# Rescheduled first, end and last rounds of the two-block attention pipeline: value-product placement and second-block tile timing

A Trainium2 kernel in raw Bass, reviewed for correctness before it was run.

## The reference

~~~python
import numpy as np
import jax
import jax.numpy as jnp
def _softmax(x, axis=-1):
    return jax.nn.softmax(x, axis=axis)
def _gelu(x):
    return jax.nn.gelu(x, approximate=True)
def _silu(x):
    return jax.nn.silu(x)
def _sigmoid(x):
    return jax.nn.sigmoid(x)
def _layernorm(x, axis=-1, eps=1e-05):
    m = jnp.mean(x, axis=axis, keepdims=True)
    v = jnp.var(x, axis=axis, keepdims=True)
    return (x - m) / jnp.sqrt(v + eps)
def _scatter_add(tgt, idx, src, axis=0):
    return tgt.at[idx].add(src)
def _segment_sum(src, seg, n):
    return jax.ops.segment_sum(src, seg, n)
kernel_name = 'mk_conv_seq_d2_conv_nchw256_r2_d65dff'
def setup_inputs(seed: int=0):
    np.random.seed(seed)
    _w = jnp.asarray
    def _rec_inputs():
        import jax
        import jax.numpy as jnp
        _gk = jax.random.key(seed)
        x = -0.0002928 + 1 * jax.random.normal(jax.random.fold_in(_gk, 1), (16, 128, 32, 32), jnp.float32)
        return x
    x = _rec_inputs()
    def _L0_conv_setup():
        import jax, jax.numpy as jnp
        import numpy as np
        from math import sqrt
        DIM = 128
        HEADS = 4
        GROUPS = min(DIM // 4, 32)
        EPS = 1e-06
        def _group_norm(x, scale, bias):
            B, C, H, W = x.shape
            xg = x.reshape(B, GROUPS, C // GROUPS, H, W)
            mean = xg.mean(axis=(2, 3, 4), keepdims=True)
            var = xg.var(axis=(2, 3, 4), keepdims=True)
            xg = (xg - mean) * jax.lax.rsqrt(var + EPS)
            x = xg.reshape(B, C, H, W)
            return x * scale[None, :, None, None] + bias[None, :, None, None]
        def _lin_ch(x, W, b):
            return jnp.einsum('bchw,cd->bdhw', x, W) + b[None, :, None, None]
        key = jax.random.key(seed)
        ks = jax.random.split(key, 10)
        B, C, H, W = (16, DIM, 32, 32)
        x = jax.random.normal(ks[0], (B, C, H, W), dtype=jnp.float32)
        s = 1.0 / sqrt(C)
        inp = {'x': x, 'gn_scale': jnp.ones((C,), jnp.float32), 'gn_bias': jnp.zeros((C,), jnp.float32), 'Wq': jax.random.normal(ks[1], (C, C), jnp.float32) * s, 'bq': jnp.zeros((C,), jnp.float32), 'Wk': jax.random.normal(ks[2], (C, C), jnp.float32) * s, 'bk': jnp.zeros((C,), jnp.float32), 'Wv': jax.random.normal(ks[3], (C, C), jnp.float32) * s, 'bv': jnp.zeros((C,), jnp.float32), 'Wp': jax.random.normal(ks[4], (C, C), jnp.float32) * s, 'bp': jnp.zeros((C,), jnp.float32)}
        return inp
    _L0_conv_all = _L0_conv_setup()
    _L0_conv_in = {k: v for k, v in _L0_conv_all.items() if k in ('gn_scale', 'gn_bias', 'Wq', 'bq', 'Wk', 'bk', 'Wv', 'bv', 'Wp', 'bp')}
    del _L0_conv_all
    def _L1_conv_setup():
        import jax, jax.numpy as jnp
        import numpy as np
        NUM_GROUPS = 8
        EPS = 1e-05
        def _group_norm(x, w, b):
            B, C, H, W = x.shape
            g = NUM_GROUPS
            xg = x.reshape(B, g, C // g, H, W)
            mean = jnp.mean(xg, axis=(2, 3, 4), keepdims=True)
            var = jnp.var(xg, axis=(2, 3, 4), keepdims=True)
            xn = (xg - mean) * jax.lax.rsqrt(var + EPS)
            xn = xn.reshape(B, C, H, W)
            return xn * w[None, :, None, None] + b[None, :, None, None]
        key = jax.random.key(seed)
        ks = jax.random.split(key, 4)
        B, C, H, W = (4, 128, 32, 32)
        x = jax.random.normal(ks[0], (B, C, H, W), dtype=jnp.float32)
        gn_w = jnp.ones((C,), dtype=jnp.float32)
        gn_b = jnp.zeros((C,), dtype=jnp.float32)
        qkv_w = jax.random.normal(ks[1], (3 * C, C), dtype=jnp.float32) * (1.0 / np.sqrt(C))
        qkv_b = jnp.zeros((3 * C,), dtype=jnp.float32)
        proj_w = jax.random.normal(ks[2], (C, C), dtype=jnp.float32) * (1.0 / np.sqrt(C))
        proj_b = jnp.zeros((C,), dtype=jnp.float32)
        return {'x': x, 'gn_w': gn_w, 'gn_b': gn_b, 'qkv_w': qkv_w, 'qkv_b': qkv_b, 'proj_w': proj_w, 'proj_b': proj_b}
    _L1_conv_all = _L1_conv_setup()
    _L1_conv_in = {k: v for k, v in _L1_conv_all.items() if k in ('gn_w', 'gn_b', 'qkv_w', 'qkv_b', 'proj_w', 'proj_b')}
    del _L1_conv_all
    return {'x': x, 'L0_conv_gn_scale': _L0_conv_in['gn_scale'], 'L0_conv_gn_bias': _L0_conv_in['gn_bias'], 'L0_conv_Wq': _L0_conv_in['Wq'], 'L0_conv_bq': _L0_conv_in['bq'], 'L0_conv_Wk': _L0_conv_in['Wk'], 'L0_conv_bk': _L0_conv_in['bk'], 'L0_conv_Wv': _L0_conv_in['Wv'], 'L0_conv_bv': _L0_conv_in['bv'], 'L0_conv_Wp': _L0_conv_in['Wp'], 'L0_conv_bp': _L0_conv_in['bp'], 'L1_conv_gn_w': _L1_conv_in['gn_w'], 'L1_conv_gn_b': _L1_conv_in['gn_b'], 'L1_conv_qkv_w': _L1_conv_in['qkv_w'], 'L1_conv_qkv_b': _L1_conv_in['qkv_b'], 'L1_conv_proj_w': _L1_conv_in['proj_w'], 'L1_conv_proj_b': _L1_conv_in['proj_b']}
def reference(x, L0_conv_gn_scale, L0_conv_gn_bias, L0_conv_Wq, L0_conv_bq, L0_conv_Wk, L0_conv_bk, L0_conv_Wv, L0_conv_bv, L0_conv_Wp, L0_conv_bp, L1_conv_gn_w, L1_conv_gn_b, L1_conv_qkv_w, L1_conv_qkv_b, L1_conv_proj_w, L1_conv_proj_b):
    import jax
    import jax.numpy as jnp
    def _L0_conv_ref(x, gn_scale, gn_bias, Wq, bq, Wk, bk, Wv, bv, Wp, bp):
        import jax, jax.numpy as jnp
        import numpy as np
        from math import sqrt
        DIM = 128
        HEADS = 4
        GROUPS = min(DIM // 4, 32)
        EPS = 1e-06
        def _group_norm(x, scale, bias):
            B, C, H, W = x.shape
            xg = x.reshape(B, GROUPS, C // GROUPS, H, W)
            mean = xg.mean(axis=(2, 3, 4), keepdims=True)
            var = xg.var(axis=(2, 3, 4), keepdims=True)
            xg = (xg - mean) * jax.lax.rsqrt(var + EPS)
            x = xg.reshape(B, C, H, W)
            return x * scale[None, :, None, None] + bias[None, :, None, None]
        def _lin_ch(x, W, b):
            return jnp.einsum('bchw,cd->bdhw', x, W) + b[None, :, None, None]
        B, C, H, W = x.shape
        dh = C // HEADS
        _x = _group_norm(x, gn_scale, gn_bias)
        q = _lin_ch(_x, Wq, bq).reshape(B, HEADS, dh, H, W)
        k = _lin_ch(_x, Wk, bk).reshape(B, HEADS, dh, H, W)
        v = _lin_ch(_x, Wv, bv).reshape(B, HEADS, dh, H, W)
        scores = jnp.einsum('bhdxy,bhdij->bhxyij', q, k) / sqrt(C)
        scores = scores.reshape(B, HEADS, H, W, H * W)
        weights = jax.nn.softmax(scores, axis=-1).reshape(B, HEADS, H, W, H, W)
        h = jnp.einsum('bhxyij,bhdij->bhdxy', weights, v).reshape(B, C, H, W)
        h = _lin_ch(h, Wp, bp)
        ret = (x + h) / sqrt(2.0)
        return ret
    def _L1_conv_ref(x, gn_w, gn_b, qkv_w, qkv_b, proj_w, proj_b):
        import jax, jax.numpy as jnp
        import numpy as np
        NUM_GROUPS = 8
        EPS = 1e-05
        def _group_norm(x, w, b):
            B, C, H, W = x.shape
            g = NUM_GROUPS
            xg = x.reshape(B, g, C // g, H, W)
            mean = jnp.mean(xg, axis=(2, 3, 4), keepdims=True)
            var = jnp.var(xg, axis=(2, 3, 4), keepdims=True)
            xn = (xg - mean) * jax.lax.rsqrt(var + EPS)
            xn = xn.reshape(B, C, H, W)
            return xn * w[None, :, None, None] + b[None, :, None, None]
        B, C, H, W = x.shape
        N = H * W
        h = _group_norm(x, gn_w, gn_b)
        h_flat = h.reshape(B, C, N).transpose(0, 2, 1)
        qkv = jnp.einsum('bnc,oc->bno', h_flat, qkv_w) + qkv_b
        q, k, v = jnp.split(qkv, 3, axis=-1)
        scale = 1.0 / jnp.sqrt(jnp.asarray(C, dtype=x.dtype))
        scores = jnp.einsum('bnc,bmc->bnm', q, k) * scale
        attn = jax.nn.softmax(scores, axis=-1)
        out = jnp.einsum('bnm,bmc->bnc', attn, v)
        out = jnp.einsum('bnc,oc->bno', out, proj_w) + proj_b
        out = out.transpose(0, 2, 1).reshape(B, C, H, W)
        return out + x
    def _gn(v, G=32, eps=1e-05):
        B_, C_, H_, W_ = v.shape
        g = v.reshape(B_, G, C_ // G, H_, W_)
        m = jnp.mean(g, axis=(2, 3, 4), keepdims=True)
        s = jnp.var(g, axis=(2, 3, 4), keepdims=True)
        return ((g - m) / jnp.sqrt(s + eps)).reshape(v.shape)
    def _ln_c(v, eps=1e-06):
        m = jnp.mean(v, axis=1, keepdims=True)
        s = jnp.var(v, axis=1, keepdims=True)
        return (v - m) / jnp.sqrt(s + eps)
    def _ln_t(v, eps=1e-05):
        m = jnp.mean(v, axis=-1, keepdims=True)
        s = jnp.var(v, axis=-1, keepdims=True)
        return (v - m) / jnp.sqrt(s + eps)
    def _to_tokens(v):
        B_, C_, H_, W_ = v.shape
        return v.reshape(B_, C_, H_ * W_).transpose(0, 2, 1)
    def _from_tokens(t, like):
        B_, C_, H_, W_ = like.shape
        return t.transpose(0, 2, 1).reshape(B_, C_, H_, W_)
    x = _L0_conv_ref(x, L0_conv_gn_scale, L0_conv_gn_bias, L0_conv_Wq, L0_conv_bq, L0_conv_Wk, L0_conv_bk, L0_conv_Wv, L0_conv_bv, L0_conv_Wp, L0_conv_bp)
    x = _L1_conv_ref(x, L1_conv_gn_w, L1_conv_gn_b, L1_conv_qkv_w, L1_conv_qkv_b, L1_conv_proj_w, L1_conv_proj_b)
    return x
_drawn_inputs = setup_inputs
def setup_inputs(seed=0):
    import zlib
    import numpy as np
    out = dict(_drawn_inputs(seed))
    spreads = {'L0_conv_gn_scale': (1.0, 0.6),
     'L0_conv_gn_bias': (0.0, 0.1),
     'L0_conv_bq': (0.0, 0.8),
     'L0_conv_bk': (0.0, 0.8),
     'L0_conv_bv': (0.0, 0.1),
     'L0_conv_bp': (0.0, 0.1),
     'L1_conv_gn_w': (1.0, 0.2),
     'L1_conv_gn_b': (0.0, 0.1),
     'L1_conv_qkv_b': (0.0, 0.1),
     'L1_conv_proj_b': (0.0, 0.1)}
    factors = {}
    for name, (base, spread) in spreads.items():
        noise = np.random.default_rng([zlib.crc32(name.encode()), seed]).standard_normal(out[name].shape)
        drawn = base * np.exp(spread * noise) if base else spread * noise
        out[name] = jnp.asarray(drawn.astype(out[name].dtype))
    for name, factor in factors.items():
        out[name] = (out[name] * factor).astype(out[name].dtype)
    return out
~~~

## The kernel before

This version passed the check below.

Parts that the change does not touch are left out, as marked.

~~~python
from contextlib import ExitStack
import math
import concourse.bass as bass
from concourse import mybir
F32 = mybir.dt.float32
F32R = mybir.dt.float32r
ALU = mybir.AluOpType
ACT = mybir.ActivationFunctionType
AX = mybir.AxisListType
C = 128
N = 1024
HALF = 512
KT = N // C
HEADS = 4
DH = C // HEADS
SPLIT = 3 * DH
STEPS = 2 * KT
NVEC = 12
RING = 4
SCALE = 1.0 / math.sqrt(C)
EPS = (1e-6, 1e-5)
WQ, WK, WV, WP = range(4)
GAMMA, BETA, BQ, BK, BV, BP = range(6)
GAPS = 4 * STEPS
MAXES = 2 * KT * HEADS
FIRST = MAXES // 2
def folded(pieces):
    out = []
    for name, arg, offset, *at in pieces:
        for back in range(4):
            here = [g - GAPS * back if g is not None and g // GAPS == back else None for g in at]
            if any(g is not None for g in here):
                out.append((name, arg, offset - back, *here))
    return out
TILE_GAPS, TILE_FIRST = 8, 41
def tile_pieces(t, first):
    return [("score1", (t, 0), 0, first, None, None),
            ("score1", (t, 1), 0, first + 1, None, None),
            ("max1", t, 0, None, None, first + 1),
            ("exp1", t, 0, None, first + 1, None),
            ("rinv", t, 0, None, None, first + 3),
            ("turn", t, 0, first + 3, first + 3, None),
            ("pv1a", t, 0, first + 5, first + 6, None),
            ("pv1b", t, 0, first + 6, None, None)]
BLOCK1 = [(p[0], p[1], -1) + p[3:] for t in range(KT) for p in tile_pieces(t, TILE_FIRST + TILE_GAPS * t)] + [
    ("out", 0, -1, GAPS + 13, None, GAPS + 13), ("out", 1, -1, GAPS + 42, None, GAPS + 43),
]
VALUES = [("pv", n, 0, 8 * n + 11, None, None) for n in range(STEPS // 2)]
MAX_EARLY = (
    19, 25, 27, 27, 28, 35, 36, 36, 38, 43, 44, 47, 51, 53, 53, 57, 59, 60, 64, 65, 66, 67, 67, 68, 69, 71, 76, 77,
    78, 81, 82, 83, 86, 87,
)
MAX_LATE = (
    19, 24, 25, 28, 29, 30, 31, 31, 33, 34, 41, 44, 45, 47, 48, 50, 51, 54, 55, 59, 60, 62, 62, 67, 68, 69, 73, 73,
    74, 79,
)
MAX_AT = sorted([(g, 0) for g in MAX_EARLY] + [(g, 1) for g in MAX_LATE])
EARLY_MAX = [("max", n, 1, g, None, g) for n, (g, late) in enumerate(MAX_AT) if not late]
LATE_MAX = [("max", n, 1, g, None, g) for n, (g, late) in enumerate(MAX_AT) if late]
SHIFTS = [
    ("gather", 0, 1, None, None, 55), ("shift", 0, 1, 58, None, 58), ("gather", 1, 1, None, None, GAPS + 24),
    ("shift", 1, 1, GAPS + 28, None, GAPS + 28),
]
NEXT0 = [
    ("stats0", 0, 2, None, None, 40), ("mean0", 0, 2, 46, None, 46), ("var0", 0, 2, 49, None, 49),
    ("affine0", 0, 2, None, None, 61), ("norm0", 0, 2, None, GAPS + 1, None),
    ("q0", 0, 2, GAPS + 5, GAPS + 5, GAPS + 5), ("q0", 1, 2, GAPS + 5, GAPS + 5, GAPS + 5),
    ("k0", 0, 2, GAPS + 6, GAPS + 6, GAPS + 8), ("k0", 1, 2, GAPS + 7, GAPS + 7, GAPS + 8),
    ("v0", 0, 2, GAPS + 11, GAPS + 11, None), ("v0", 1, 2, GAPS + 20, GAPS + 20, None),
]
CHAIN = [
    ("save", 0, 0, None, 34, None), ("sums", 0, 0, 45, 45, None), ("recip", (0, 0), 0, None, None, 49),
    ("recip", (0, 1), 0, None, None, 52), ("recip", (0, 2), 0, None, None, 54), ("recip", (0, 3), 0, None, None, 57),
    ("proj", 0, 0, 61, None, 61), ("stats1", 0, 0, None, None, 62), ("save", 1, 0, None, GAPS + 2, None),
    ("sums", 1, 0, GAPS + 7, GAPS + 7, None), ("recip", (1, 0), 0, None, None, GAPS + 10),
    ("recip", (1, 1), 0, None, None, GAPS + 11), ("recip", (1, 2), 0, None, None, GAPS + 15),
    ("recip", (1, 3), 0, None, None, GAPS + 15), ("proj", 1, 0, GAPS + 19, None, GAPS + 19),
    ("stats1", 1, 0, None, None, GAPS + 20), ("mean1", 0, 0, GAPS + 22, None, GAPS + 22),
    ("var1", 0, 0, GAPS + 23, None, GAPS + 24), ("affine1", 0, 0, None, None, GAPS + 27),
    ("norm1", 0, 0, None, GAPS + 31, None), ("q1", 0, 0, GAPS + 36, GAPS + 36, GAPS + 37),
    ("q1", 1, 0, GAPS + 36, GAPS + 36, GAPS + 37), ("k1", 0, 0, GAPS + 38, GAPS + 38, GAPS + 39),
    ("k1", 1, 0, GAPS + 38, GAPS + 38, GAPS + 39), ("v1", 0, 0, GAPS + 40, GAPS + 40, None),
    ("v1", 1, 0, GAPS + 41, GAPS + 41, None),
]
ROUND = folded(EARLY_MAX + BLOCK1 + VALUES + CHAIN + NEXT0 + SHIFTS + LATE_MAX)
ADD_THEN = {
    2: (("scale", 1, -1),), 4: (("form", 0, 0),), 6: (("rstd", 1, -1),), 20: (("rstd", 0, 2), ("scale", 0, 0),),
}
HEAD = [
    ("norm0", 0, 0, None, 0, None), ("stats0", 0, 1, None, None, 0),
    ("q0", 0, 0, 1, 1, 1), ("k0", 0, 0, 2, 2, 2), ("mean0", 0, 1, 3, None, 3), ("k0", 1, 0, 4, 4, 4),
    ("q0", 1, 0, 5, 5, 5), ("var0", 0, 1, 6, None, 6),
] + [("max", n, 0, 10 + n, None, 10 + n) for n in range(FIRST)] + [
    ("v0", 0, 0, 18, 18, None), ("v0", 1, 0, 19, 19, None), ("affine0", 0, 1, None, None, 20),
    ("gather", 0, 0, None, None, 10 + FIRST), ("shift", 0, 0, 11 + FIRST, None, 11 + FIRST)]
HEAD_GAPS = 12 + FIRST
FIRST_MAX = [*range(4), *(g for g in range(10, 24) for _ in range(2))]
ROUND_FIRST = [p for p in ROUND if (p[0] not in ("max", "gather", "shift") or p[2]) and p[:3] != ("pv", 0, 0)] + [
    ("pv", 0, 0, 8, None, None)] + [
    ("max", FIRST + n, 0, g, None, g) for n, g in enumerate(FIRST_MAX)] + [
    ("gather", 1, 0, None, None, 24), ("shift", 1, 0, 25, None, 25)]
END_AT = {(KT - 5 + n, -2): g for n, g in enumerate((1, 9, 18, 27, 36))}
END_AT.update({(0, -1): 46, (1, -1): 55})
def end_tile_pieces(t, offset, first):
    return [("score1", (t, 0), offset, first, None, None), ("score1", (t, 1), offset, first + 1, None, None),
            ("max1", t, offset, None, None, first + 1), ("exp1", t, offset, None, first + 1, None),
            ("rinv", t, offset, None, None, first + 3), ("turn", t, offset, first + 4, first + 4, None),
            ("pv1a", t, offset, first + 7, first + 8, None), ("pv1b", t, offset, first + 8, None, None)]
TILE_PIECES = ("score1", "max1", "exp1", "rinv", "turn", "pv1a", "pv1b")
END_PIECES = [("out", 1, -2, 45, None, 45), ("pv", 0, 0, 8, None, None)] + [
    (name, arg, -1, g, g, g) for name, arg, g in (("q1", 0, 38), ("q1", 1, 38), ("k1", 0, 40), ("k1", 1, 40))] + [
    ("v1", 0, -1, 45, 45, None), ("v1", 1, -1, 45, 45, None)]
ROUND_END = [p for p in ROUND if p[0] not in TILE_PIECES and p[:3] not in [q[:3] for q in END_PIECES]] + [
    p for (t, offset), first in END_AT.items() for p in end_tile_pieces(t, offset, first)] + END_PIECES
DIRECT = 2
LAST_TILE, LAST_FIRST, LAST_SPACE = 2, 3, 4
def last_tile_pieces(t, offset, first):
    return [("score1", (t, 0), offset, first, None, None), ("score1", (t, 1), offset, first, None, None),
            ("max1", t, offset, None, None, first), ("exp1", t, offset, None, first + 1, None),
            ("rinv", t, offset, None, None, first + 2), ("turn", t, offset, first + 5, first + 5, None),
            ("pv1a", t, offset, first + 10, first + 10, None), ("pv1b", t, offset, first + 10, None, None)]
def tile_of(piece):
    return piece[1][0] if piece[0] == "score1" else piece[1]
LAST_TILES = [(t, -2) for t in range(LAST_TILE, KT)] + [(t, -1) for t in range(KT)]
LAST_AT = {tile: LAST_FIRST + LAST_SPACE * n for n, tile in enumerate(LAST_TILES)}
LAST_BLOCK1 = [p for tile in LAST_TILES for p in last_tile_pieces(*tile, LAST_AT[tile])]
LAST_CHAIN = [
    ("save", 1, -1, None, 4, None), ("sums", 1, -1, 4, 4, None), ("recip", (1, 0), -1, None, None, 5),
    ("recip", (1, 1), -1, None, None, 5), ("recip", (1, 2), -1, None, None, 8), ("recip", (1, 3), -1, None, None, 8),
    ("proj", 1, -1, 14, None, 14), ("stats1", 1, -1, None, None, 14),
    ("mean1", 0, -1, 16, None, 15), ("var1", 0, -1, 17, None, 16), ("affine1", 0, -1, None, None, 17),
    ("norm1", 0, -1, None, 18, None),
    ("q1", 0, -1, 22, 22, 22), ("q1", 1, -1, 22, 22, 22), ("k1", 0, -1, 24, 24, 24), ("k1", 1, -1, 24, 24, 24),
    ("v1", 0, -1, 34, 34, None), ("v1", 1, -1, 34, 34, None),
]
ROUND_LAST = [p for p in folded(VALUES) if p[2] == -1] + LAST_CHAIN + LAST_BLOCK1 + [
    ("out", 0, -2, LAST_AT[3, -2] + 11, None, LAST_AT[3, -2] + 11),
    ("out", 1, -2, LAST_AT[KT - 1, -2] + 11, None, LAST_AT[KT - 1, -2] + 11),
    ("out", 0, -1, LAST_AT[3, -1] + 11, None, LAST_AT[3, -1] + 11),
    ("out", 1, -1, LAST_AT[KT - 1, -1] + 11, None, LAST_AT[KT - 1, -1] + 11),
]
LAST_GAPS = LAST_AT[KT - 1, -1] + 12
PE, SC, VE = 3, 4, 5
BANKED = {"max": VE, "q0": VE, "k0": VE, "q1": VE, "k1": VE, "v0": SC, "v1": SC, "mean0": VE, "var0": VE, "mean1": VE,
          "var1": VE, "shift": VE, "sums": SC, "proj": VE, "out": VE}
IN_ACC = ("q0", "k0", "q1", "k1")
def rounds_of(images):
    return [("head", 0, HEAD_GAPS)] + [("round", i, GAPS if i < images else LAST_GAPS) for i in range(images + 1)]
def pieces_of(kind, i, engine, gap, images):
    table = (HEAD if kind == "head" else ROUND_FIRST if i == 0 else ROUND_END if i == images - 1
             else ROUND_LAST if i == images else ROUND)
    return [(p[0], p[1], i + p[2]) for p in table if p[engine] == gap and 0 <= i + p[2] < images]
def all_pieces(engine, images):
    out, before = [], 0
    for kind, i, gaps in rounds_of(images):
        out += [(piece, before + gap) for gap in range(gaps) for piece in pieces_of(kind, i, engine, gap, images)]
        before += gaps
    return out
def in_head(piece):
    return head_maximum(piece) or (piece[2] == 0 and piece[0] in ("q0", "k0", "v0"))
def head_maximum(piece):
    return piece[0] == "max" and piece[2] == 0 and piece[1] < FIRST
BANKS = 5
FIRST_PIECES = [(("mean0", 0, 0), -1), (("var0", 0, 0), -1)]
def bank_uses(images):
    back = {VE: dict(all_pieces(VE, images)), SC: dict(all_pieces(SC, images))}
    uses, counts, last, free = {}, [[0, 0] for _ in range(BANKS)], [None] * BANKS, [(-1, 0)] * BANKS
    for piece, _ in FIRST_PIECES + all_pieces(PE, images):
        if piece[0] in BANKED:
            shared = (0, 1, 3, 4) if in_head(piece) else (0, 1)
            in_acc = piece[0] in IN_ACC and piece[1] == 0 and piece != ("k0", 0, 0)
            b = 2 if in_acc else min(shared, key=lambda n: free[n])
            uses[piece] = (b, sum(counts[b]), counts[b][0], counts[b][1], last[b])
            last[b] = BANKED[piece[0]]
            free[b] = (back[last[b]].get(piece, -1), len(uses))
            counts[b][0 if last[b] == VE else 1] += 1
    return uses
def bass_two_attention_blocks(nc, x, weights, vectors, constants, out):
    images = x.shape[0]
    x_dram = x.rearrange("b c h w -> b c (h w)")
    out_dram = out.rearrange("b c h w -> b c (h w)")
    uses = bank_uses(images)
    TWO_SETS = KT * (images - 2) + LAST_TILE
    def bank_of(piece):
        return uses[piece][0]
    def filled(piece):
        return uses[piece][1] + 1
    def given_back(piece):
        return uses[piece][2 if BANKED[piece[0]] == VE else 3] + 1
    def tile_set(j, t):
        return (t - LAST_TILE) % 2 if KT * j + t >= TWO_SETS else 0
    def tiles_before(j, t):
        T = KT * j + t
        return T if T <= TWO_SETS else T - 1
    def block_of(i, half, kt):
        return i * 2 * (KT - 1) + half * (KT - 1) + kt - 1
    def ring_slot(i, half, kt):
        return block_of(i, half, kt) % RING
    with ExitStack() as ctx:
        def sb(name, shape, dt=F32):
            return ctx.enter_context(nc.sbuf_tensor(name, shape, dt))
        def ps(name, shape, dt=F32):
            return ctx.enter_context(nc.psum_tensor(name, shape, dt))
        def sem(name):
            return ctx.enter_context(nc.semaphore(name))
        wts = sb("wts", [C, 8, C])
        vecs = sb("vecs", [C, NVEC])
        consts = sb("consts", [C, 3, C])
        wq_scaled = sb("wq_scaled", [C, 2, C])
        bq_scaled = sb("bq_scaled", [C, 2])
        wp_scaled = sb("wp_scaled", [C, C])
        wv_turned = sb("wv_turned", [C, C])
        wv_proj = sb("wv_proj", [C, C])
        proj_bias = sb("proj_bias", [C, 2])
        ones = sb("ones", [C, DH])
        minus_half = sb("minus_half", [C, 1])
        xin = sb("xin", [C, N])
        x1 = sb("x1", [C, 3, N])
        xh = sb("xh", [C, N])
        part = [sb(n, [C, N], F32R) for n in ("q_hi", "q_lo", "k_hi", "k_lo")]
        part1 = [sb(n, [C, N], F32R) for n in ("q1_hi", "q1_lo", "k1_hi", "k1_lo")]
        qs = sb("q_stack", [C, 3, HEADS, HALF], F32R)
        ks = sb("k_stack", [C, 2, HEADS, N], F32R)
        v0 = sb("v0", [C, 2, KT, C])
        v1 = sb("v1", [C, KT, C])
        probs = sb("probs", [C, RING, HEADS, HALF])
        sum0 = sb("sum0", [C, 2, HEADS, HALF])
        probs1 = sb("probs1", [C, N])
        turned = sb("turned", [C, N])
        mixed1 = sb("mixed1", [C, KT, C])
        mix = sb("mix", [C, N])
        rb = sb("rb", [C, N])
        halfmax = sb("halfmax", [C, HEADS, KT, 2])
        rowmax = sb("rowmax", [C, 2, HEADS * KT // 2])
        neg = sb("neg", [HEADS * KT // 2, C], F32R)
        negmax = sb("negmax", [C, KT])
        rowsum = sb("rowsum", [C, KT])
        rowinv = sb("rowinv", [C, KT])
        stats = [sb(f"stats{b}", [C, 2, 6]) for b in range(2)]
        mv = [sb(f"mv{b}", [C, 2]) for b in range(2)]
        gn = [sb(f"gn{b}", [C, 7]) for b in range(2)]
        DIFF, NEGMEAN, VARIN, VAREPS, RSTD, GAIN, OFFSET = range(7)
        parts_dram = nc.dram_tensor("parts_dram", (4, C, N), F32).ap()
# ... lines 244 to 257 left out
        GN_STEPS = 5
# ... lines 259 to 265 left out
        STACK_DMAS = 3
# ... lines 267 to 272 left out
        ADDS = 2 * (KT - 1)
# ... lines 274 to 285 left out
        PREP_PE, PREP_VE = 4, 9
# ... lines 287 to 318 left out
        def _(sp):
# ... lines 320 to 325 left out
            def put_parts(i):
                for n, which in enumerate(("q0", "k0")):
                    sp.wait_ge(hi_done[0], max(hi_count(0, n, half, i) for half in range(2)))
                    sp.dma_start(parts_dram[2 * n], part[2 * n][:, :].bitcast(F32)).then_inc(parts_out[n], 16)
# ... lines 330 to 332 left out
            def stack_queries(i, half):
                sp.wait_ge(parts_out[0], 32 * (i + 1))
                if 2 * i + half >= 3:
                    sp.wait_ge(score_full, 4 * KT * (2 * i + half - 2) + (half == 0))
                for group, k in enumerate((0, 1, 0)):
                    sp.dma_start(qs[DH * group:DH * (group + 1), q_half(i, half), :, :].bitcast(F32),
                                 parts_dram[k][:, halves(half)].rearrange("(h r) n -> r h n", h=HEADS)).then_inc(
                                     stacked_q[half], 16)
            def stack_keys(i, half):
                sp.wait_ge(parts_out[1], 32 * (i + 1))
                for group, k in enumerate((2, 2, 3)):
                    sp.dma_start(ks[DH * group:DH * (group + 1), i % 2, :, halves(half)].bitcast(F32),
                                 parts_dram[k][:, halves(half)].rearrange("(h r) n -> r h n", h=HEADS)).then_inc(
# ... lines 346 to 364 left out
            for i in range(images):
# ... lines 366 to 377 left out
                if i >= 2:
                    store(i - 2, 1)
                if i >= 2 and has0(i + 1):
                    sp.wait_ge(stored, 32 * (i - 1))
                    sp.dma_start(x1[:, (i + 1) % 3, :], x_dram[i + 1]).then_inc(x1_loaded, 16)
# ... lines 383 to 389 left out
        def _(pool):
# ... lines 391 to 423 left out
            for i in range(images):
                for n in range(2 * ADDS - (2 * DIRECT if i == images - 1 else 0)):
                    half, kt, two = n // ADDS, n // 2 % (KT - 1) + 1, n % 2
                    add(i, half, kt, two)
                    for piece, arg, offset in ADD_THEN.get(n, ()):
                        if has0(i + offset):
                            if piece == "form":
                                form_x1(i + offset)
                            elif piece == "scale":
                                scale(arg, i + offset)
                            else:
                                rstd(arg, i + offset)
            scale(1, images - 1)
            rstd(1, images - 1)
        @block.scalar
        def _(act):
            def exp(i, index):
                n, h = divmod(index, 4)
                half, kt = divmod(n, KT)
                if h == 0 and kt == 0:
                    if i:
                        piece = ("sums", half, i - 1)
                        act.wait_ge(bank_full[bank_of(piece)], filled(piece))
                elif h == 0 and block_of(i, half, kt) >= RING:
                    before = block_of(i, half, kt) - RING
                    bi, rest = divmod(before, 2 * (KT - 1))
# ... lines 450 to 480 left out
            def norm(b, i):
                act.wait_ge(affine_done[b], i + 1)
                if b == 0 and i == 1:
                    act.wait_ge(xin_loaded, 16 * (i + 1))
                before = ("v1", 1, i - 3) if b == 0 else ("v0", 1, min(i + 2, images - 1))
                if before[2] >= 0:
                    act.wait_ge(bank_full[bank_of(before)], filled(before))
# ... lines 488 to 493 left out
            def high(b, which, half, i):
                piece = ("qk"[which] + str(b), half, i)
                p = bank_of(piece)
                act.wait_ge(bank_full[p], filled(piece))
                if (which, half) == (0, 0) and i and b == 0:
                    if i == 1:
                        act.wait_ge(rowmax_done, 1)
                    for stacked in (*stacked_q, *stacked_k):
                        act.wait_ge(stacked, 16 * STACK_DMAS * i)
                elif (which, half) == (0, 0) and i:
                    act.wait_ge(score1_full, 2 * KT * i)
                bias = bq_scaled[:, b:b + 1] if which == 0 else vec(b, BK)
                act.activation((part, part1)[b][2 * which][:, halves(half)], banks[p][:, :], ACT.Identity,
                               bias=bias).then_inc(hi_done[b], 1)
            def value(b, half, i):
                piece = (f"v{b}", half, i)
                p = bank_of(piece)
                act.wait_ge(bank_full[p], filled(piece))
                if b == 0 and half == 0 and i >= 2:
                    act.wait_ge(pv_done, STEPS * (i - 1))
                if b == 1 and half == 0 and i:
                    act.wait_ge(pv1_done, KT * i)
                dst = v0[:, i % 2, :, :] if b == 0 else v1[:, :, :]
                act.copy(dst[:, 4 * half:4 * half + 4, :].rearrange("p t n -> p (t n)"),
                         banks[p][:, :]).then_inc(bank_free[p][SC], 1)
# ... lines 519 to 530 left out
            for kind, i, gaps in rounds_of(images):
                for gap in range(gaps):
                    if kind == "round" and has0(i):
                        exp(i, gap)
                    for name, arg, img in pieces_of(kind, i, SC, gap, images):
                        if name == "turn":
                            evict(img, arg)
                        elif name == "pv1a":
                            oevict(img, arg)
                        elif name == "exp1":
                            exp1(img, arg)
                        elif name == "save":
                            save(img, arg)
                        elif name in ("norm0", "norm1"):
                            norm(int(name[-1]), img)
                        elif name in ("q0", "q1", "k0", "k1"):
                            high(int(name[-1]), "qk".index(name[0]), arg, img)
                        elif name in ("v0", "v1"):
                            value(int(name[-1]), arg, img)
                        elif name == "sums":
                            row_sums(img, arg)
        @block.vector
        def _(dve):
# ... lines 554 to 663 left out
            for kind, i, gaps in rounds_of(images):
                for gap in range(gaps):
                    for name, arg, img in pieces_of(kind, i, VE, gap, images):
# ... lines 667 to 675 left out
                        elif name in ("var0", "var1"):
                            group_var(int(name[-1]), img)
                        elif name in ("affine0", "affine1"):
                            affine(int(name[-1]), img)
                        elif name in ("q0", "q1", "k0", "k1"):
                            low(int(name[-1]), "qk".index(name[0]), arg, img)
                        elif name == "gather":
# ... lines 683 to 696 left out
        def _(pe):
            def score(i, index):
                n, h = divmod(index, 4)
                half, kt = divmod(n, KT)
                if i == 0 and index == 0:
                    pe.wait_ge(prep_pool, 3)
                if kt == 0 and h == 0:
                    pe.wait_ge(shift_loaded, 16 * (2 * i + half + 1))
                    pe.wait_ge(stacked_q[half], 16 * STACK_DMAS * (i + 1))
# ... lines 706 to 709 left out
                pe.matmul(score_bank(i, index), ks[0:SPLIT + 1, i % 2, h, tile(kt)],
                          qs[0:SPLIT + 1, q_half(i, half), h, :], start=True, stop=True).then_inc(score_full, 1)
            def pv(i, n):
                half, kt = divmod(n, KT)
                if n == 0:
                    piece = ("v0", 1, i)
                    pe.wait_ge(bank_free[bank_of(piece)][SC], given_back(piece))
                if kt == 0:
                    if 2 * i + half:
                        pe.wait_ge(saved, 2 * i + half)
                    piece = ("k0", 0, i + 1) if half == 0 else ("k1", 0, i - 1)
                    if has0(piece[2]):
                        pe.wait_ge(bank_free[2][VE], given_back(piece))
                pe.wait_ge(exp_done, 4 * (STEPS * i + n + 1))
                for h in range(HEADS):
                    src = sum0[:, half, h, :] if kt == 0 else probs[:, ring_slot(i, half, kt), h, :]
                    mm = pe.matmul(acc[head(h), :], v0[:, i % 2, kt, head(h)], src, start=kt == 0, stop=kt == KT - 1,
                                   tile_position=(0, DH * h))
                mm.then_inc(pv_done, 1)
            def score1(j, t, half):
                if t == 0 and half == 0:
                    for piece in [(which, h, j) for which in ("q1", "k1") for h in range(2)]:
                        pe.wait_ge(bank_free[bank_of(piece)][VE], given_back(piece))
                    if j == 0:
                        for n in range(FIRST):
                            pe.wait_ge(bank_free[bank_of(("max", n, 0))][VE], given_back(("max", n, 0)))
                T = KT * j + t
                if half == 0 and T == TWO_SETS + 1:
                    pe.wait_ge(exp_done, 4 * STEPS * images)
                elif half == 0 and T:
                    pe.wait_ge(oevicted if T <= TWO_SETS else evicted, tiles_before(j, t))
                q_hi, q_lo, k_hi, k_lo = part1
                dst = score1_pair(j, t)[:, halves(half)]
                pe.matmul(dst, q_hi[:, tile(t)], k_hi[:, halves(half)], start=True, stop=False)
                pe.matmul(dst, q_hi[:, tile(t)], k_lo[:, halves(half)], start=False, stop=False)
                pe.matmul(dst, q_lo[:, tile(t)], k_hi[:, halves(half)], start=False,
                          stop=True).then_inc(score1_full, 1)
            def turn(j, t):
                pe.wait_ge(exp1_done, KT * j + t + 1)
                for kt in range(KT):
                    mm = pe.transpose(score1_pair(j, t)[:, tile(kt)], probs1_of(j, t)[:, tile(kt)], identity)
                mm.then_inc(turned_full, 1)
            def pv1(j, t, part_of):
                if part_of == 0:
                    if t == 0:
                        before = ("v1", 1, j)
                        pe.wait_ge(bank_free[bank_of(before)][SC], given_back(before))
                    pe.wait_ge(evicted, KT * j + t + 1)
                    if KT * j + t > TWO_SETS:
                        pe.wait_ge(oevicted, KT * j + t)
                for kt in range(4 * part_of, 4 * part_of + 4):
                    mm = pe.matmul(out1(j, t), turned_of(j, t)[:, tile(kt)], v1[:, kt, :], start=kt == 0,
                                   stop=kt == KT - 1)
                if part_of == 1:
                    mm.then_inc(pv1_done, 1)
            def work(piece):
                name, arg, i = piece
                p, n, by_ve, by_sc, last = uses[piece]
                if n:
                    pe.wait_ge(bank_free[p][last], by_ve if last == VE else by_sc)
                if p == 2 and (name == "q1" or i):
                    pe.wait_ge(saved, 2 * (i - 1) if name[-1] == "0" else min(2 * i + 3, 2 * images))
                dst = banks[p]
                b = int(name[-1]) if name[-1] in "01" else 0
                if name == "max":
                    t, half, h = max_of(arg)
                    if head_maximum(piece):
                        if arg in (0, FIRST // 2):
                            for part_of in (("q0", 0, 0), ("k0", half, 0)):
                                pe.wait_ge(bank_free[bank_of(part_of)][VE], given_back(part_of))
                        for n, (q, k) in enumerate(((0, 2), (0, 3), (1, 2))):
                            mm = pe.matmul(dst[:, :], part[q][head(h), tile(t)], part[k][head(h), halves(half)],
                                           start=n == 0, stop=n == 2, tile_position=(DH * h, 0))
                        mm.then_inc(bank_full[p], 1)
                        return
                    if arg % FIRST == 0:
                        pe.wait_ge(stacked_q[arg // FIRST], 16 * STACK_DMAS * (i + 1))
                    if arg in (0, FIRST // 2) or (arg, i) == (FIRST, 0):
                        pe.wait_ge(stacked_k[half], 16 * STACK_DMAS * (i + 1))
                    mm = pe.matmul(dst[:, :], qs[0:SPLIT, q_half(i, arg // FIRST), h, tile(t % 4)],
                                   ks[0:SPLIT, i % 2, h, halves(half)], start=True, stop=True)
                elif name[0] in "qk":
                    pe.wait_ge(norm_done[b], i + 1)
                    weight = wq_scaled[:, b, :] if name[0] == "q" else w(b, WK)
                    mm = pe.matmul(dst[:, :], weight, xh[:, halves(arg)], start=True, stop=True)
                elif name in ("v0", "v1"):
                    weight = w(0, WV) if b == 0 else wv_proj[:, :]
                    for t in range(4):
                        mm = pe.matmul(dst[:, tile(t)], xh[:, tile(4 * arg + t)], weight, start=True, stop=True)
                elif name in ("mean0", "mean1"):
                    pe.wait_ge(gn_step[b], GN_STEPS * i + 3)
                    mm = pe.matmul(dst[:, 0:1], consts[:, 1 + b, :], mv[b][:, 0:1], start=True, stop=True)
                elif name in ("var0", "var1"):
                    pe.wait_ge(gn_step[b], GN_STEPS * i + 4)
                    mm = pe.matmul(dst[:, 0:1], consts[:, 1 + b, :], gn[b][:, VARIN:VARIN + 1], start=True, stop=True)
                elif name == "shift":
                    pe.wait_ge(rowmax_done, 2 * i + arg + 1)
                    mm = pe.transpose(dst[0:HEADS * KT // 2, 0:C], rowmax[:, arg, :], identity)
                elif name == "sums":
                    direct = range(KT - DIRECT, KT) if (i, arg) == (images - 1, 1) else ()
                    for two in range(2):
                        pe.wait_ge(added[two], (KT - 1) * (2 * i + arg + 1) - len(direct))
                    for kt in (0, *direct):
                        for h in range(HEADS):
                            src = probs[:, ring_slot(i, arg, kt), h, :] if kt else sum0[:, arg, h, :]
                            mm = pe.matmul(dst[head(h), :], ones[:, :], src, start=kt == 0,
                                           stop=kt == (direct[-1] if direct else 0), tile_position=(0, DH * h))
                elif name == "proj":
                    pe.wait_ge(scaled, 2 * i + arg + 1)
                    mm = pe.matmul(dst[:, :], wp_scaled[:, :], mix[:, halves(arg)], start=True, stop=True)
                elif name == "out":
                    pe.wait_ge(oevicted, KT * i + 4 * (arg + 1))
                    for t in range(4):
                        mm = pe.transpose(dst[:, tile(t)], mixed1[:, 4 * arg + t, :], identity)
                mm.then_inc(bank_full[p], 1)
            pe.wait_ge(const_loaded, 48)
            work(("mean0", 0, 0))
            pe.matmul(acc[:, 0:1], w(0, WP), vec(0, BV), start=True, stop=True).then_inc(prep_pe, 1)
            pe.matmul(scores[:, 0, 0:1], w(1, WP), vec(1, BV), start=True, stop=True).then_inc(prep_pe, 1)
            pe.transpose(scores1[:, 0:C], w(1, WV), identity).then_inc(prep_pe, 1)
            work(("var0", 0, 0))
            pe.wait_ge(prep_ve, 6)
            pe.matmul(scores1[:, HALF:HALF + C], wv_turned[:, :], w(1, WP), start=True, stop=True).then_inc(prep_pe, 1)
            pe.wait_ge(prep_ve, PREP_VE)
            for kind, i, gaps in rounds_of(images):
                for gap in range(gaps):
                    if kind == "round" and has0(i):
                        score(i, gap)
                    for piece in pieces_of(kind, i, PE, gap, images):
                        name, arg, img = piece
                        if name == "pv":
                            pv(img, 2 * arg)
                            pv(img, 2 * arg + 1)
                        elif name == "score1":
                            score1(img, *arg)
                        elif name in ("pv1a", "pv1b"):
                            pv1(img, arg, "ab".index(name[-1]))
                        elif name == "turn":
                            turn(img, arg)
                        else:
                            work(piece)
def kernel(**inputs):
    import numpy as np
    import concourse.bacc as bacc
    from concourse.bass_utils import run_bass_kernel_spmd as run
    a = {k: np.ascontiguousarray(v) for k, v in inputs.items()}
    wq1, wk1, wv1 = a["L1_conv_qkv_w"].reshape(3, C, C)
    weights = np.ascontiguousarray(np.stack(
        [a["L0_conv_Wq"], a["L0_conv_Wk"], a["L0_conv_Wv"], a["L0_conv_Wp"],
         wq1.T, wk1.T, wv1.T, a["L1_conv_proj_w"].T], axis=1))
    bq1, bk1, bv1 = a["L1_conv_qkv_b"].reshape(3, C)
    vectors = np.ascontiguousarray(np.stack(
        [a["L0_conv_gn_scale"], a["L0_conv_gn_bias"], a["L0_conv_bq"], a["L0_conv_bk"], a["L0_conv_bv"],
         a["L0_conv_bp"], a["L1_conv_gn_w"], a["L1_conv_gn_b"], bq1, bk1, bv1, a["L1_conv_proj_b"]], axis=1))
    channel = np.arange(C)
    constants = np.stack(
        [np.eye(C)] + [(channel[:, None] // g == channel[None, :] // g) / g for g in (C // 32, C // 8)],
        axis=1).astype(np.float32)
    arrays = {"x_dram": a["x"], "weights_dram": weights, "vectors_dram": vectors,
              "constants_dram": np.ascontiguousarray(constants)}
    nc = bacc.Bacc("TRN2", target_bir_lowering=False, num_devices=1)
    args = [nc.dram_tensor(n, v.shape, mybir.dt.from_np(v.dtype), kind="ExternalInput").ap() for n, v in arrays.items()]
    out = nc.dram_tensor("out_0_dram", a["x"].shape, F32, kind="ExternalOutput").ap()
    bass_two_attention_blocks(nc, *args, out)
    return run(nc, [arrays], core_ids=[0]).results[0]["out_0_dram"]
~~~

## The change

The change tightens the boundary rounds of a hand-scheduled pipeline. In the first and end rounds the opening pair of value products is split into `pv_a` and `pv_b`, so that step 0 can run at gap 5 and step 1 at gap 11 instead of both at gap 8. The end round now takes its second-block tiles at the regular spacing from `TILE_FIRST` and `TILE_GAPS`, with shorter turn-to-product distances, and fits eight tiles instead of seven. `LAST_TILE` becomes 3, so the drain round starts one tile later and is shorter.

~~~diff
--- before.py
+++ after.py
@@ -95,26 +95,25 @@
     ("gather", 0, 0, None, None, 10 + FIRST), ("shift", 0, 0, 11 + FIRST, None, 11 + FIRST)]
 HEAD_GAPS = 12 + FIRST
 FIRST_MAX = [*range(4), *(g for g in range(10, 24) for _ in range(2))]
 ROUND_FIRST = [p for p in ROUND if (p[0] not in ("max", "gather", "shift") or p[2]) and p[:3] != ("pv", 0, 0)] + [
-    ("pv", 0, 0, 8, None, None)] + [
+    ("pv_a", 0, 0, 5, None, None), ("pv_b", 0, 0, 11, None, None)] + [
     ("max", FIRST + n, 0, g, None, g) for n, g in enumerate(FIRST_MAX)] + [
     ("gather", 1, 0, None, None, 24), ("shift", 1, 0, 25, None, 25)]
-END_AT = {(KT - 5 + n, -2): g for n, g in enumerate((1, 9, 18, 27, 36))}
-END_AT.update({(0, -1): 46, (1, -1): 55})
 def end_tile_pieces(t, offset, first):
     return [("score1", (t, 0), offset, first, None, None), ("score1", (t, 1), offset, first + 1, None, None),
             ("max1", t, offset, None, None, first + 1), ("exp1", t, offset, None, first + 1, None),
             ("rinv", t, offset, None, None, first + 3), ("turn", t, offset, first + 4, first + 4, None),
-            ("pv1a", t, offset, first + 7, first + 8, None), ("pv1b", t, offset, first + 8, None, None)]
+            ("pv1a", t, offset, first + 6, first + 7, None), ("pv1b", t, offset, first + 7, None, None)]
+END_AT = {(n % KT, n // KT - 2): TILE_FIRST + TILE_GAPS * n - GAPS for n in range(3, 3 + KT)}
 TILE_PIECES = ("score1", "max1", "exp1", "rinv", "turn", "pv1a", "pv1b")
-END_PIECES = [("out", 1, -2, 45, None, 45), ("pv", 0, 0, 8, None, None)] + [
-    (name, arg, -1, g, g, g) for name, arg, g in (("q1", 0, 38), ("q1", 1, 38), ("k1", 0, 40), ("k1", 1, 40))] + [
-    ("v1", 0, -1, 45, 45, None), ("v1", 1, -1, 45, 45, None)]
-ROUND_END = [p for p in ROUND if p[0] not in TILE_PIECES and p[:3] not in [q[:3] for q in END_PIECES]] + [
+END_PIECES = [("out", 0, -2, 16, None, 16), ("pv_a", 0, 0, 5, None, None), ("pv_b", 0, 0, 11, None, None),
+              ("affine1", 0, -1, None, None, 30), ("norm1", 0, -1, None, 33, None)]
+ROUND_END = [p for p in ROUND if p[0] not in TILE_PIECES and p[:3] != ("pv", 0, 0)
+             and p[:3] not in [q[:3] for q in END_PIECES]] + [
     p for (t, offset), first in END_AT.items() for p in end_tile_pieces(t, offset, first)] + END_PIECES
 DIRECT = 2
-LAST_TILE, LAST_FIRST, LAST_SPACE = 2, 3, 4
+LAST_TILE, LAST_FIRST, LAST_SPACE = 3, 3, 4
 def last_tile_pieces(t, offset, first):
     return [("score1", (t, 0), offset, first, None, None), ("score1", (t, 1), offset, first, None, None),
             ("max1", t, offset, None, None, first), ("exp1", t, offset, None, first + 1, None),
             ("rinv", t, offset, None, None, first + 2), ("turn", t, offset, first + 5, first + 5, None),
@@ -836,18 +835,19 @@
                     if kind == "round" and has0(i):
                         score(i, gap)
                     for piece in pieces_of(kind, i, PE, gap, images):
                         name, arg, img = piece
-                        if name == "pv":
+                        if name in ("pv", "pv_a"):
                             pv(img, 2 * arg)
+                        if name in ("pv", "pv_b"):
                             pv(img, 2 * arg + 1)
                         elif name == "score1":
                             score1(img, *arg)
                         elif name in ("pv1a", "pv1b"):
                             pv1(img, arg, "ab".index(name[-1]))
                         elif name == "turn":
                             turn(img, arg)
-                        else:
+                        elif name in BANKED:
                             work(piece)
 def kernel(**inputs):
     import numpy as np
     import concourse.bacc as bacc
~~~

## The check

The check is the build for the chip, then a run in the instruction-level simulator with its race detector on. The run must end, and the outputs must be finite and agree with the reference within bounds. The ways it can end:

A. it passes
B. a data race: two accesses to the same memory (SBUF, PSUM or DRAM) that nothing orders, a PSUM bank conflict among them
C. a semaphore race: a wait that different increments can meet, or an increment or clear that is not ordered with a wait and can change what the wait sees
D. deadlock or hang: instructions wait on each other for ever, whether the build finds the cycle, the simulator stops, or the run times out
E. NaN or inf turns up in an output or on the way
F. wrong values: finite, but they differ from the reference by more than the check allows
G. a read of memory that was never written or still holds another tile's data, or an access out of bounds
H. the build refuses the kernel: no space, an operand or instruction that the hardware rules do not allow, or a check of the builder such as low-precision accumulation
I. the chip stops the program with an error

## The review, before the run

The constants are KT = 8, STEPS = 16, GAPS = 64, FIRST = 32 and images = 16. Each engine runs its stream in order, PE, Activation and Vector walking `for gap in range(gaps)` and emitting the pieces whose entry for that engine equals the gap.

**`pv_a` at gap 5 of the first round (least trust).**
- `pv(0, 0)` has kt = 0 and half = 0, so it selects `piece = ("k0", 0, i + 1)`, which is `("k0", 0, 1)`. Image 1 exists, so PE executes `pe.wait_ge(bank_free[2][VE], given_back(piece))`.
- That k0 piece comes from `("k0", 0, 2, GAPS + 6, GAPS + 6, GAPS + 8)`. Folded back one round it is offset 1, with PE gap 6, SC gap 6 and VE gap 8.
- In `bank_uses`, bank 2 takes q0 half 0 of image 0 (head), q0 half 0 of image 1 (round 0, gap 5), then k0 half 0 of image 1 (gap 6). All three are given back by VE, so `given_back` is 2 + 1 = 3.
- When PE reaches `pv_a`, only the two q0 matmuls into bank 2 have been issued, so the semaphore can reach at most 2. The third increment needs DVE's `low` on k0. That needs PE's k0 matmul at gap 6, behind the wait in the same stream.
- PE therefore waits on its own later instruction. The old gap 8 came after the k0 matmul, and regular rounds use gap 11.
- Dropping the wait would not help. k0 uses the accumulator bank and would overwrite the accumulation just started.

**`pv_a` at gap 5 of the end round.** Here i = 15 and `has0(16)` is false, so the k0 wait is skipped. The remaining waits are `saved` ≥ 30, four exps of the round and the return of `("v0", 1, 15)`, which is at gap 20 of round 14. The last value products of image 14 are at PE gap 3 and the save is at SC gap 2, so this place closes.

**End-round tiles.**
- `END_AT` gives first = 1, 9, 17, 25, 33, 41, 49, 57. The last is tile 2 of offset -1, which is image 14.
- `end_tile_pieces` gives that tile `turn` at 61, `pv1a` on PE at 63, and both `pv1a` on SC and `pv1b` on PE at 57 + 7 = 64.
- The round visits gaps 0 to 63, and these pieces are not passed through `folded`. Nothing in `ROUND_LAST` repeats them, because `LAST_TILES` starts at tile 3. The second half of the product and its `oevict` are never emitted.
- `TWO_SETS` is 8·14 + 3 = 115. `score1(14, 3, 0)` has T = 115 and waits for `oevicted` ≥ 115, while only tiles 0 to 113 deliver, giving 114. This is a second permanent wait, and it would appear if the first were repaired. The old table ended at 55 + 8 = 63 and fitted.

**Dispatch.** A plain `pv` meets both `if` tests and issues both steps. `pv_a` issues the even step and falls through without reaching `work`, and `pv_b` issues the odd step. Guarding `work` with `name in BANKED` covers every piece that `work` handles. Safe.

**Table construction.** `TILE_FIRST` and `TILE_GAPS` are defined above their use. `LAST_AT[3, -2]` still exists. The replaced `affine1` and `norm1` keep their order: affine at 30, norm at 33, q1 at 36. `out 0` at 16 follows tile 3's `oevict` at SC gap 8. No lookup fails and no piece is duplicated, so the Python construction completes.

**Races, values and memory.** The changed pieces still carry their waits. No shape, dtype, allocation or arithmetic changed. Before round 0, gap 5, the PE order is as before. The Trainium skill's PSUM page warns about silent loss when accumulation groups share a bank, but the k0 wait stops PE before that can happen.

**Chances:** A 1%, B 1%, C 1%, D 95%, E 0%, F 1%, G 0%, H 1%, I 0%.

Forecast: D

## The result

The version deadlocked.

~~~text
DeadlockException: Deadlock detected!
simulate(): machine quiescent with 30 timeline(s) still parked — deadlock:
  core 0 I-11080: parked on SemWait { wait: SyncWait { sync_type: semaphore, id: 116, ant_name: Some("bank_free_ve2"), wait_mode: sem_ge_imm, wait_value: Some(3), wait_reg: None }, receive_overhead_ns: 12 }
  core 0 I-2268: parked on SemWait { wait: SyncWait { sync_type: semaphore, id: 140, ant_name: Some("score_full"), wait_mode: sem_ge_imm, wait_value: Some(7), wait_reg: None }, receive_overhead_ns: 8 }
  core 0 I-2270: parked on DeviceAcquire { device: Engine { engine: Activation, component: WAIT_STAGE }, role: OTHER, parts: DeviceParts { mask: 65535, mode: 0 } }
  core 0 I-2272: parked on DeviceAcquire { device: Engine { engine: Activation, component: WAIT_STAGE }, role: OTHER, parts: DeviceParts { mask: 65535, mode: 0 } }
  core 0 I-2274: parked on DeviceAcquire { device: Engine { engine: Activation, component: WAIT_STAGE }, role: OTHER, parts: DeviceParts { mask: 65535, mode: 0 } }
  core 0 I-2276: parked on DeviceAcquire { device: Engine { engine: Activation, component: WAIT_STAGE }, role: OTHER, parts: DeviceParts { mask: 65535, mode: 0 } }
  core 0 I-2278: parked on DeviceAcquire { device: Engine { engine: Activation, component: WAIT_STAGE }, role: OTHER, parts: DeviceParts { mask: 65535, mode: 0 } }
  core 0 I-2280: parked on DeviceAcquire { device: Engine { engine: Activation, component: WAIT_STAGE }, role: OTHER, parts: DeviceParts { mask: 65535, mode: 0 } }
  core 0 I-2282: parked on DeviceAcquire { device: Engine { engine: Activation, component: WAIT_STAGE }, role: OTHER, parts: DeviceParts { mask: 65535, mode: 0 } }
  core 0 I-2284: parked on DeviceAcquire { device: Engine { engine: Activation, component: WAIT_STAGE }, role: OTHER, parts: DeviceParts { mask: 65535, mode: 0 } }
  core 0 I-2292: parked on DeviceAcquire { device: Engine { engine: Activation, component: ISSUE_QUEUE }, role: OTHER, parts: DeviceParts { mask: 65535, mode: 0 } }
  core 0 I-703: parked on SemWait { wait: SyncWait { sync_type: semaphore, id: 142, ant_name: Some("pv_done"), wait_mode: sem_ge_imm, wait_value: Some(1), wait_reg: None }, receive_overhead_ns: 35 }
  core 0 I-705: parked on DeviceAcquire { device: Engine { engine: Pool, component: WAIT_STAGE }, role: OTHER, parts: DeviceParts { mask: 65535, mode: 0 } }
  core 0 I-7141: parked on SemWait { wait: SyncWait { sync_type: semaphore, id: 130, ant_name: Some("hi_done0"), wait_mode: sem_ge_imm, wait_value: Some(
~~~

## The repair

A later version passed the same check. Against the failing version:

~~~diff
--- before.py
+++ after.py
@@ -103,42 +103,44 @@
     return [("score1", (t, 0), offset, first, None, None), ("score1", (t, 1), offset, first + 1, None, None),
             ("max1", t, offset, None, None, first + 1), ("exp1", t, offset, None, first + 1, None),
             ("rinv", t, offset, None, None, first + 3), ("turn", t, offset, first + 4, first + 4, None),
             ("pv1a", t, offset, first + 6, first + 7, None), ("pv1b", t, offset, first + 7, None, None)]
 END_AT = {(n % KT, n // KT - 2): TILE_FIRST + TILE_GAPS * n - GAPS for n in range(3, 3 + KT)}
 TILE_PIECES = ("score1", "max1", "exp1", "rinv", "turn", "pv1a", "pv1b")
 END_PIECES = [("out", 0, -2, 16, None, 16), ("pv_a", 0, 0, 5, None, None), ("pv_b", 0, 0, 11, None, None),
               ("affine1", 0, -1, None, None, 30), ("norm1", 0, -1, None, 33, None)]
 ROUND_END = [p for p in ROUND if p[0] not in TILE_PIECES and p[:3] != ("pv", 0, 0)
-             and p[:3] not in [q[:3] for q in END_PIECES]] + [
-    p for (t, offset), first in END_AT.items() for p in end_tile_pieces(t, offset, first)] + END_PIECES
+             and p[:3] not in [q[:3] for q in END_PIECES]] + END_PIECES
+END_TILES = folded([p for (t, offset), first in END_AT.items() for p in end_tile_pieces(t, offset, first)])
 DIRECT = 2
 LAST_TILE, LAST_FIRST, LAST_SPACE = 3, 3, 4
 def last_tile_pieces(t, offset, first):
     return [("score1", (t, 0), offset, first, None, None), ("score1", (t, 1), offset, first, None, None),
             ("max1", t, offset, None, None, first), ("exp1", t, offset, None, first + 1, None),
             ("rinv", t, offset, None, None, first + 2), ("turn", t, offset, first + 5, first + 5, None),
             ("pv1a", t, offset, first + 10, first + 10, None), ("pv1b", t, offset, first + 10, None, None)]
 def tile_of(piece):
     return piece[1][0] if piece[0] == "score1" else piece[1]
 LAST_TILES = [(t, -2) for t in range(LAST_TILE, KT)] + [(t, -1) for t in range(KT)]
-LAST_AT = {tile: LAST_FIRST + LAST_SPACE * n for n, tile in enumerate(LAST_TILES)}
+LAST_AT = {tile: LAST_FIRST + LAST_SPACE * n + 3 * (tile[1] == -1) for n, tile in enumerate(LAST_TILES)}
 LAST_BLOCK1 = [p for tile in LAST_TILES for p in last_tile_pieces(*tile, LAST_AT[tile])]
 LAST_CHAIN = [
     ("save", 1, -1, None, 4, None), ("sums", 1, -1, 4, 4, None), ("recip", (1, 0), -1, None, None, 5),
     ("recip", (1, 1), -1, None, None, 5), ("recip", (1, 2), -1, None, None, 8), ("recip", (1, 3), -1, None, None, 8),
     ("proj", 1, -1, 14, None, 14), ("stats1", 1, -1, None, None, 14),
     ("mean1", 0, -1, 16, None, 15), ("var1", 0, -1, 17, None, 16), ("affine1", 0, -1, None, None, 17),
     ("norm1", 0, -1, None, 18, None),
-    ("q1", 0, -1, 22, 22, 22), ("q1", 1, -1, 22, 22, 22), ("k1", 0, -1, 24, 24, 24), ("k1", 1, -1, 24, 24, 24),
+    ("q1", 0, -1, 20, 20, 20), ("q1", 1, -1, 20, 20, 20), ("k1", 0, -1, 22, 22, 22), ("k1", 1, -1, 22, 22, 22),
     ("v1", 0, -1, 34, 34, None), ("v1", 1, -1, 34, 34, None),
 ]
-ROUND_LAST = [p for p in folded(VALUES) if p[2] == -1] + LAST_CHAIN + LAST_BLOCK1 + [
+LATER = [p for p in END_TILES if p[2] == -2 and tile_of(p) < LAST_TILE]
+ROUND_END += [p for p in END_TILES if p not in LATER]
+ROUND_LAST = LATER + [p for p in folded(VALUES) if p[2] == -1] + LAST_CHAIN + LAST_BLOCK1 + [
     ("out", 0, -2, LAST_AT[3, -2] + 11, None, LAST_AT[3, -2] + 11),
     ("out", 1, -2, LAST_AT[KT - 1, -2] + 11, None, LAST_AT[KT - 1, -2] + 11),
     ("out", 0, -1, LAST_AT[3, -1] + 11, None, LAST_AT[3, -1] + 11),
     ("out", 1, -1, LAST_AT[KT - 1, -1] + 11, None, LAST_AT[KT - 1, -1] + 11),
 ]
 LAST_GAPS = LAST_AT[KT - 1, -1] + 12
 PE, SC, VE = 3, 4, 5
 BANKED = {"max": VE, "q0": VE, "k0": VE, "q1": VE, "k1": VE, "v0": SC, "v1": SC, "mean0": VE, "var0": VE, "mean1": VE,
           "var1": VE, "shift": VE, "sums": SC, "proj": VE, "out": VE}
@@ -154,26 +156,27 @@
     for kind, i, gaps in rounds_of(images):
         out += [(piece, before + gap) for gap in range(gaps) for piece in pieces_of(kind, i, engine, gap, images)]
         before += gaps
     return out
 def in_head(piece):
     return head_maximum(piece) or (piece[2] == 0 and piece[0] in ("q0", "k0", "v0"))
 def head_maximum(piece):
     return piece[0] == "max" and piece[2] == 0 and piece[1] < FIRST
 BANKS = 5
+NOT_IN_ACC = (("k0", 0, 0), ("q0", 0, 1), ("k0", 0, 1))
 FIRST_PIECES = [(("mean0", 0, 0), -1), (("var0", 0, 0), -1)]
 def bank_uses(images):
     back = {VE: dict(all_pieces(VE, images)), SC: dict(all_pieces(SC, images))}
     uses, counts, last, free = {}, [[0, 0] for _ in range(BANKS)], [None] * BANKS, [(-1, 0)] * BANKS
     for piece, _ in FIRST_PIECES + all_pieces(PE, images):
         if piece[0] in BANKED:
             shared = (0, 1, 3, 4) if in_head(piece) else (0, 1)
-            in_acc = piece[0] in IN_ACC and piece[1] == 0 and piece != ("k0", 0, 0)
+            in_acc = piece[0] in IN_ACC and piece[1] == 0 and piece not in NOT_IN_ACC
             b = 2 if in_acc else min(shared, key=lambda n: free[n])
             uses[piece] = (b, sum(counts[b]), counts[b][0], counts[b][1], last[b])
             last[b] = BANKED[piece[0]]
             free[b] = (back[last[b]].get(piece, -1), len(uses))
             counts[b][0 if last[b] == VE else 1] += 1
     return uses
 def bass_two_attention_blocks(nc, x, weights, vectors, constants, out):
     images = x.shape[0]
     x_dram = x.rearrange("b c h w -> b c (h w)")
@@ -711,19 +714,19 @@
             def pv(i, n):
                 half, kt = divmod(n, KT)
                 if n == 0:
                     piece = ("v0", 1, i)
                     pe.wait_ge(bank_free[bank_of(piece)][SC], given_back(piece))
                 if kt == 0:
                     if 2 * i + half:
                         pe.wait_ge(saved, 2 * i + half)
                     piece = ("k0", 0, i + 1) if half == 0 else ("k1", 0, i - 1)
-                    if has0(piece[2]):
+                    if has0(piece[2]) and piece not in NOT_IN_ACC:
                         pe.wait_ge(bank_free[2][VE], given_back(piece))
                 pe.wait_ge(exp_done, 4 * (STEPS * i + n + 1))
                 for h in range(HEADS):
                     src = sum0[:, half, h, :] if kt == 0 else probs[:, ring_slot(i, half, kt), h, :]
                     mm = pe.matmul(acc[head(h), :], v0[:, i % 2, kt, head(h)], src, start=kt == 0, stop=kt == KT - 1,
                                    tile_position=(0, DH * h))
                 mm.then_inc(pv_done, 1)
             def score1(j, t, half):
                 if t == 0 and half == 0:
~~~

## Which parts matter

Each of these was run through the same check:

- the repair without its part at lines 170 to 170 (from `in_acc = piece[0] in IN_ACC and piece[1] == 0 and piece != ("k0", 0, 0`) of the failing version: failed with a data race ("PsumBankConflict: PSUM bank conflict (core 0): Activation READ(acc) and the earlier PE WRITE(acc) both use PSUM bank 3, partitions 0-31, and nothing orders them: the earlier instruction is PE instruction #130 and engine Activation is only synchronized with PE instructions through #128. Two engines may not access one 2048-byte PSUM bank within the same 32-partition quadrant at the same time, reads included and whether or not their bytes overlap (here partitions 0-31 on PE and 0-127 on Activation): the bank is one single-ported RAM per partition and the ha")
- only the part of the repair at lines 112 to 113 (from `and p[:3] not in [q[:3] for q in END_PIECES]] + [`) of the failing version: deadlocked, as before
- only the part of the repair at lines 124 to 124 (from `LAST_AT = {tile: LAST_FIRST + LAST_SPACE * n for n, tile in enumerate(`) of the failing version: deadlocked, as before
- only the part of the repair at lines 163 to 163 (from `FIRST_PIECES = [(("mean0", 0, 0), -1), (("var0", 0, 0), -1)]`) of the failing version: deadlocked, as before
- the repair without its part at lines 124 to 124 (from `LAST_AT = {tile: LAST_FIRST + LAST_SPACE * n for n, tile in enumerate(`) of the failing version: deadlocked, as before
- the repair without its part at lines 132 to 135 (from `("q1", 0, -1, 22, 22, 22), ("q1", 1, -1, 22, 22, 22), ("k1", 0, -1, 24`) of the failing version: deadlocked, as before

## Why

**The fault that the tool reports.** In `ROUND_FIRST`, `("pv_a", 0, 0, 5, None, None)` puts the first value product of image 0 at PE gap 5. With half 0, `pv(0, 0)` selects `("k0", 0, 1)` and executes `pe.wait_ge(bank_free[2][VE], given_back(piece))`.

`bank_uses` gives bank 2 to three pieces up to and including that one: `("q0", 0, 0)` in the head, `("q0", 0, 1)` at gap 5 and `("k0", 0, 1)` at gap 6. Vector hands all three back, so the wait value is 3. The tool prints exactly that for `bank_free_ve2`.

In the PE stream the waiter stands at gap 5 and the k0 matmul at gap 6, after it. Vector gives the third increment only after that matmul. PE therefore waits for work that follows in its own stream, and the count cannot pass 2.

Two of the other printed waits follow from this. PE has issued the scores of gaps 0 to 5, so `score_full` is 6 and Activation waits for 7. No value product has completed, so Pool waits for `pv_done` 1.

**Three more permanent waits behind it, by arithmetic.**
- Tile 2 of image 14 has `first` 57. Its Activation `pv1a` and PE `pv1b` fall on gap 64, outside the round. `oevicted` stops at 114, while `score1(14, 3, 0)` needs 115.
- `LAST_TILE = 3` moves tile 0 of image 15 to gap 3 + 4·5 = 23. Its `score1` needs that image's `k1` given back, but `k1` is at PE gap 24.
- The same tile's `pv1a` is at 23 + 10 = 33 and needs `v1`, which is at PE gap 34. With `LAST_TILE = 2` the tile stood at 27, and both orders held.

**The repair.** `NOT_IN_ACC` and the new `in_acc` line move q0 and k0, half 0, of image 1 from the accumulator to the shared banks. Without that move it would not be sound for `pv` to skip the wait. The other piece in bank 2, `("q0", 0, 0)`, is returned before round 0, because the head maxima wait for it. This is a cure.

The run without the `in_acc` line shows the difference. The wait is then dropped while the pieces stay in `acc`, and the check reports a PSUM bank conflict between an Activation read and a PE write of `acc`. Defining `NOT_IN_ACC` alone changes nothing, and that run deadlocked.

The `END_TILES` and `LATER` lines carry the two pieces at gap 64 to gap 0 of the last round. The added 3 in `LAST_AT` moves tile 0 of image 15 to 26, so `score1` follows `k1` and `pv1a`, at 36, follows `v1`. The repair without the `LAST_AT` line deadlocked. `k1` at 22 already precedes `score1` at 23 there, so `pv1a` at 33 before `v1` at 34 explains it.

None of these last lines touches the wait in the printed message. Lines 112 to 113 alone, and line 124 alone, still deadlocked.

**What stays open.** The partial deadlocks carry no message, so "as before" does not prove which wait stopped them. The run without lines 132 to 135 also removes `LATER` and `ROUND_END += ...`, leaving the end round with no second-block tiles. It therefore does not test moving q1 and k1 to 20 and 22. By code order, with the tile at 26, `k1` at 24 would still come before `score1` (not run).

The dispatch edits, including `elif name in BANKED`, are unchanged in the version that passed.

## On a chip

A chip would hang as well: the in-order PE stream would sit at a semaphore wait whose last increment depends on a later PE matmul. This rests on the code and on the Trainium skill's "Debugging Trainium Hangs", which lists unsatisfiable semaphore waits as a cause of kernel hangs; no chip run is shown.

## The review in hindsight

The forecast was right, and the deciding step was the count on bank 2: two returns possible, three required, with the k0 matmul one gap later in the same PE stream. The tool printed the same semaphore and value. The remark that dropping the wait would not help was borne out by the run without the `in_acc` line, which ended in a PSUM bank conflict.

The missing pieces at gap 64 were also found, and the repair carries them over.

One gap is real. The review used `LAST_TILE` for `TWO_SETS` and for "`LAST_TILES` starts at tile 3", and noted that `LAST_AT[3, -2]` exists, but did not recompute `LAST_AT` for image 15. Setting 3 + 4·5 = 23 against `k1` at 24, and 33 against `v1` at 34, would have shown two further self-waits in `ROUND_LAST`. They did not affect the first failure, but by code order a repair of the two faults that the review named, keeping `LAST_TILE = 3`, would have deadlocked again (not run).

## What to carry to other kernels

When a piece is moved earlier in a hand-written schedule, list each wait it executes, follow the awaited count back through the other engines, and check that nothing it depends on stands later in the waiting engine's own stream. Before dropping a wait that became impossible, check which buffer it guarded and what else orders the accesses to it; here the wait dropped without the bank move became a PSUM bank conflict. After changing a table constant, recompute every position derived from it, and check that no piece falls beyond the last gap that the loop visits.
